# A change to a kernel

A Trainium2 kernel in Tile for eight cores. Each change is traced through the code before it is run; then its result is given, and at the end why.

## The inputs

From the reference program:

~~~python
kernel_name = 'mk_flamingo_gated_d1_seqx_r8_c419df'
~~~

The reference program's inputs, by name, type and shape, before any split over the cores:

~~~text
x: bfloat16 [8, 256, 128]
ctx_1024: bfloat16 [8, 512, 128]
g_xattn: bfloat16 [1]
g_ffn: bfloat16 [1]
L0_xattn_ln_gamma: bfloat16 [128]
L0_xattn_ln_beta: bfloat16 [128]
L0_xattn_w_q: bfloat16 [128, 1024]
L0_xattn_w_kv: bfloat16 [128, 2048]
L0_xattn_w_out: bfloat16 [1024, 128]
L0_xattn_b_out: bfloat16 [128]
L0_xattn_gate: bfloat16 [1]
L0_ffn_gate_w: bfloat16 [128, 8]
L0_ffn_w1: bfloat16 [8, 128, 512]
L0_ffn_w2: bfloat16 [8, 512, 128]
~~~

## The kernel

This version passes the check below.

~~~python
import math
from concourse import bass, mybir
from concourse.libnrt import PhysicalAddress, get_dma_mask_from_physical, logical_to_physical_core_id
_AX = ("core_a", "core_b", "hbm")
F32 = mybir.dt.float32
BF = mybir.dt.bfloat16
I32 = mybir.dt.int32
ACT = mybir.ActivationFunctionType
ALU = mybir.AluOpType
ENG = mybir.EngineType
X = mybir.AxisListType.X
def input_shard_spec():
    return {"x": (_AX, None, None), "ctx_1024": (_AX, None, None)}
def kernel(tc, ins, outs):
    nc = tc.nc
    out = outs[0]
    V, S, G, T = nc.vector, nc.scalar, nc.gpsimd, nc.tensor
    NP = 8
    CAP = 160.0
    EPS = 1e-5
    with (
        tc.manual_schedule(engines={ENG.PE, ENG.Activation, ENG.DVE}),
        tc.sbuf_pool(name="const", bufs=1) as cp,
        tc.sbuf_pool(name="work", bufs=3) as wp,
        tc.psum_pool(name="ps_j", bufs=4) as psj,
    ):
        S.preload_act_table_set("natural_log_exp_and_others")
        x_sb = cp.tile([128, 2, 128], BF, name="x_sb")
        ctx_sb = cp.tile([128, 4, 128], BF, name="ctx_sb")
        wqa = cp.tile([128, 256], BF, name="wqa")
        wqb = cp.tile([128, 768], BF, name="wqb")
        wka = cp.tile([128, 256], BF, name="wka")
        wkb = cp.tile([128, 768], BF, name="wkb")
        wv = cp.tile([128, 1024], BF, name="wv")
        wo = cp.tile([128, 8, 128], BF, name="wo")
        w1 = cp.tile([128, 8, 512], BF, name="w1")
        w2 = cp.tile([128, 8, 4, 128], BF, name="w2")
        gw = cp.tile([128, 8], BF, name="gw")
        gb = cp.tile([128, 2], BF, name="gb")
        bcol = cp.tile([128, 1], BF, name="bcol")
        gta = cp.tile([128, 2], BF, name="gta")
        gtf = cp.tile([128, 1], BF, name="gtf")
        nc.sync.dma_start(out=x_sb[:], in_=ins["x"][0].rearrange("(p q) d -> p q d", q=2))
        nc.scalar.dma_start(out=ctx_sb[:], in_=ins["ctx_1024"][0].rearrange("(p k) d -> p k d", k=4))
        nc.sync.dma_start(out=wka[:], in_=ins["L0_xattn_w_kv"][:, 0:256])
        nc.scalar.dma_start(out=gb[:, 0:1], in_=ins["L0_xattn_ln_gamma"][:].unsqueeze(1))
        nc.sync.dma_start(out=gb[:, 1:2], in_=ins["L0_xattn_ln_beta"][:].unsqueeze(1))
        nc.sync.dma_start(out=wqa[:], in_=ins["L0_xattn_w_q"][:, 0:256])
        nc.sync.dma_start(out=wv[:], in_=ins["L0_xattn_w_kv"][:, 1024:2048])
        nc.sync.dma_start(out=wkb[:], in_=ins["L0_xattn_w_kv"][:, 256:1024])
        nc.sync.dma_start(out=wqb[:], in_=ins["L0_xattn_w_q"][:, 256:1024])
        nc.sync.dma_start(out=wo[:], in_=ins["L0_xattn_w_out"].rearrange("(c p) d -> p c d", p=128))
        nc.sync.dma_start(out=w1[:], in_=ins["L0_ffn_w1"].rearrange("e d f -> d e f"))
        nc.sync.dma_start(out=w2[:], in_=ins["L0_ffn_w2"].rearrange("e (p c) d -> p e c d", c=4))
        ident = cp.tile([128, 128], BF, name="ident")
        tri = cp.tile([128, 128], BF, name="tri")
        ones = cp.tile([128, 256], BF, name="ones")
        onef = cp.tile([128, 1], F32, name="onef")
        gg = cp.tile([128, 18], BF, name="gg")
        gxg = cp.tile([128, 18], BF, name="gxg")
        gf = cp.tile([128, 9], F32, name="gf")
        gfx = cp.tile([128, 9], F32, name="gfx")
        bcc = cp.tile([128, 1], F32, name="bcc")
        bcb = cp.tile([128, 128], BF, name="bcb")
        warm = cp.tile([128, 512], BF, name="warm")
        wgt = cp.tile([128, 2, 8], F32, name="wgt")
        eps1 = cp.tile([128, 1], F32, name="eps1")
        eps2 = cp.tile([128, 1], F32, name="eps2")
        every = cp.tile([128, 8, 256], BF, name="every")
        allc = cp.tile([128, 8, 8], BF, name="allc")
        rmask = cp.tile([128, 8, 8], BF, name="rmask")
        vaug = cp.tile([128, 4, 16, 66], BF, name="vaug")
        V.memset(ones[:], 1.0)
        V.memset(warm[:], 0.0)
        V.memset(eps1[:], EPS)
        V.memset(eps2[:], EPS * EPS)
        V.memset(onef[:], 1.0)
        V.memset(vaug[:, :, :, 64:65], 1.0)
        V.memset(gf[:, 8:9], 1.0 / 128)
        G.dma_start(out=gta[:, 0:1], in_=ins["g_xattn"][:].partition_broadcast(128))
        G.dma_start(out=gta[:, 1:2], in_=ins["L0_xattn_gate"][:].partition_broadcast(128))
        G.affine_select(out=ident[:], in_=ones[:, 0:128], compare_op=ALU.is_equal, fill=0.0, base=0, pattern=[[-1, 128]], channel_multiplier=1)
        G.dma_start(out=bcol[:], in_=ins["L0_xattn_b_out"][:].unsqueeze(1))
        G.dma_start(out=gw[:], in_=ins["L0_ffn_gate_w"][:, :])
        G.dma_start(out=gtf[:], in_=ins["g_ffn"][:].partition_broadcast(128))
        pid = nc.partition_id()
        tabd = nc.inline_tensor(_rank_table(), name="rank_table")
        G.dma_start(out=rmask[:].rearrange("p r e -> p (r e)"), in_=tabd[bass.ds(pid, 1), :].rearrange("a b -> (a b)").partition_broadcast(128))
        def warmup(n, cols=512):
            d = psj.tile([128, 512], F32, name="wu", tag="pj")
            for i in range(n):
                T.matmul(d[:, 0:cols], ones[:, 0:128], warm[:, 0:cols], start=True, stop=True)
        warmup(5)
        ctxT = cp.tile([128, 512], BF, name="ctxT")
        tp = psj.tile([128, 4, 128], BF, name="tp", tag="pj")
        for k in range(4):
            T.transpose(tp[:, k, :], ctx_sb[:, k, :], ident[:])
        st = cp.tile([128, 2, 6], F32, name="st")
        mv = cp.tile([128, 2, 2], F32, name="mv")
        r1 = cp.tile([128, 2], F32, name="r1")
        xh = cp.tile([128, 2, 128], BF, name="xh")
        xc = cp.tile([128, 2, 128], BF, name="xc")
        for q in range(2):
            V.bn_stats(st[:, q, :], x_sb[:, q, :])
        for q in range(2):
            V.bn_aggr(mv[:, q, :], st[:, q, :])
        S.activation(r1[:], mv[:, :, 1], ACT.Ln, bias=eps2[:], scale=1.0 + EPS)
        S.activation(r1[:], r1[:], ACT.Exp, scale=-0.5)
        S.copy(ctxT[:], tp[:].rearrange("p a b -> p (a b)"))
        gbf = cp.tile([128, 2], F32, name="gbf")
        for q in range(2):
            V.tensor_scalar(xh[:, q, :], x_sb[:, q, :], mv[:, q, 0:1], r1[:, q:q + 1], op0=ALU.subtract, op1=ALU.mult)
        V.tensor_copy(gbf[:], gb[:])
        for q in range(2):
            G.tensor_scalar(xc[:, q, :], x_sb[:, q, :], mv[:, q, 0:1], None, op0=ALU.subtract)
        tga = cp.tile([128, 2], F32, name="tga")
        tgf = cp.tile([128, 1], F32, name="tgf")
        gx = cp.tile([128, 1], F32, name="gx")
        def tanh(dst, src):
            S.activation(dst[:], src[:], ACT.Exp, scale=2.0)
            S.activation(dst[:], dst[:], ACT.Ln, bias=onef[:])
            S.activation(dst[:], dst[:], ACT.Exp, scale=-1.0)
            G.tensor_scalar(dst[:], dst[:], -2.0, 1.0, op0=ALU.mult, op1=ALU.add)
        tanh(tga, gta)
        G.tensor_tensor(gx[:], tga[:, 0:1], tga[:, 1:2], op=ALU.mult)
        for q in range(2):
            ks = slice(q * 64, q * 64 + 64)
            G.affine_select(out=tri[ks].rearrange("p (a b) -> p a b", a=2), in_=ones[ks, 0:128].rearrange("p (a b) -> p a b", a=2), compare_op=ALU.is_ge, fill=0.0, base=-q, pattern=[[1, 2], [2, 64]], channel_multiplier=-2)
        G.iota(wgt[:], pattern=[[0, 2], [-1, 8]], base=8, channel_multiplier=0, allow_small_or_imprecise_dtypes=True)
        G.memset(allc[:], 0.0)
        wsa = cp.tile([128, 8, 64], F32, name="wsa")
        wsb = cp.tile([128, 8, 32], F32, name="wsb")
        woc = cp.tile([128, 8, 128], BF, name="woc")
        G.tensor_tensor(wsa[:], wo[:, :, 0:64], wo[:, :, 64:128], op=ALU.add)
        a, b, n = wsa, wsb, 32
        while n >= 1:
            G.tensor_tensor(b[:, :, 0:n], a[:, :, 0:n], a[:, :, n:2 * n], op=ALU.add)
            a, b, n = b, a, n // 2
        G.tensor_scalar(a[:, :, 0:1], a[:, :, 0:1], 1.0 / 128, None, op0=ALU.mult)
        wof = cp.tile([128, 8, 128], F32, name="wof")
        G.tensor_tensor(wof[:], wo[:], a[:, :, 0:1].to_broadcast([128, 8, 128]), op=ALU.subtract)
        G.tensor_scalar(woc[:], wof[:], gx[:], None, op0=ALU.mult)
        G.memset(every[:], 0.0)
        xT = cp.tile([128, 256], BF, name="xT")
        qT = cp.tile([128, NP, 256], BF, name="qT")
        kT = cp.tile([128, NP, 512], BF, name="kT")
        recall = cp.tile([128, NP, 2, 2, 1], F32, name="recall")
        aTall = cp.tile([128, NP, 2, 128], BF, name="aTall")
        x2 = cp.tile([128, 2, 128], F32, name="x2")
        xcT = cp.tile([128, 256], BF, name="xcT")
        xr = cp.tile([128, 256], BF, name="xr")
        woT = cp.tile([128, 8, 128], BF, name="woT")
        wgg = cp.tile([128, 8, 18], BF, name="wgg")
        pts, pvs, ats = {}, {}, {}
        def proj_k(p, ev=None):
            a = psj.tile([128, 512], F32, name="kq", tag="pj")
            w = wka[:, p * 128:(p + 1) * 128] if p < 2 else wkb[:, (p - 2) * 128:(p - 1) * 128]
            T.matmul(a[:], w, ctxT[:], start=True, stop=True)
            (ev or V.tensor_copy)(kT[:, p, :], a[:])
        def proj_q(p, n=2, ev=None):
            b = psj.tile([128, n, 256], F32, name="qq", tag="pj")
            for i in range(n):
                r = p + i
                w = wqa[:, r * 128:(r + 1) * 128] if r < 2 else wqb[:, (r - 2) * 128:(r - 1) * 128]
                T.matmul(b[:, i], w, xT[:], start=True, stop=True)
            (ev or V.tensor_copy)(qT[:, p:p + n, :], b[:])
        def proj_v(j, kk):
            a = psj.tile([128, 2, 4, 64], F32, name="vv", tag="pj")
            for i in range(2):
                k = kk * 2 + i
                T.matmul(a[:, i], ctxT[:, k * 128:(k + 1) * 128], wv[:, j * 256:j * 256 + 256], start=True, stop=True)
            V.tensor_copy(vaug[:, kk * 2:kk * 2 + 2, j * 4:j * 4 + 4, 0:64], a[:])
        with (
            tc.psum_pool(name="ps_s", bufs=2) as pss,
        ):
            def smm(p, kh):
                sc = pss.tile([128, 2, 2, 256], F32, name="sc", tag="sc")
                for i in range(2):
                    kc = kh * 2 + i
                    for h in range(2):
                        T.matmul(sc[:, h, i, :], kT[h * 64:h * 64 + 64, p, kc * 128:(kc + 1) * 128], qT[h * 64:h * 64 + 64, p, :], start=True, stop=True)
                pts[p, kh] = sc
            def sexp(p, kh):
                pt = wp.tile([128, 2, 2, 256], BF, name="pt", tag="pt", bufs=5)
                S.activation(pt[:], pts[p, kh][:], ACT.Exp, scale=0.125)
                pts[p, kh] = pt
            def smmh(p, hf):
                sc = pss.tile([128, 2, 4, 128], F32, name="sc", tag="sc")
                for kc in range(4):
                    for h in range(2):
                        T.matmul(sc[:, h, kc, :], kT[h * 64:h * 64 + 64, p, kc * 128:(kc + 1) * 128], qT[h * 64:h * 64 + 64, p, hf * 128:(hf + 1) * 128], start=True, stop=True)
                pt = wp.tile([128, 2, 4, 128], BF, name="pt", tag="pt", bufs=5)
                S.activation(pt[:], sc[:], ACT.Exp, scale=0.125)
                pts[p, hf] = pt
            def pvmmh(p, hf, pv=None, then=None):
                pv = psj.tile([128, 2, 65], F32, name="pv", tag="pj") if pv is None else pv
                for kc in range(4):
                    for h in range(2):
                        T.matmul(pv[:, h, :], pts[p, hf][:, h, kc, :], vaug[:, kc, 2 * p + h, 0:65], start=(kc == 0 and h == 0 and (hf == 1 or p == 6)), stop=(kc == 3), skip_group_check=True)
                if hf:
                    V.reciprocal(recall[:, p, hf], pv[:, :, 64:65])
                    if then:
                        then()
                    at = wp.tile([128, 2, 64], BF, name="ath", tag="ath", bufs=2)
                    V.tensor_tensor(at[:], pv[:, :, 0:64], recall[:, p, hf].to_broadcast([128, 2, 64]), op=ALU.mult)
                    ats[p, hf] = at[:]
            def pvmm(p, kh):
                if kh == 0:
                    pvs[p] = psj.tile([128, 2, 2, 65], F32, name="pv", tag="pj")
                pv, pt = pvs[p], pts[p, kh]
                for i in range(2):
                    kc = kh * 2 + i
                    for h in range(2):
                        for q in range(2):
                            first = kh == 0 and i == 0 and h == 0 and q == 0
                            T.matmul(pv[:, q, h, :], pt[:, h, i, q * 128:(q + 1) * 128], vaug[:, kc, 2 * p + h, 0:65], start=first, stop=(kc == 3), skip_group_check=True)
            def norm(p):
                pv = pvs[p]
                V.reciprocal(recall[:, p], pv[:, :, :, 64:65])
                at = wp.tile([128, 2, 2, 64], BF, name="at", tag="at")
                V.tensor_tensor(at[:], pv[:, :, :, 0:64], recall[:, p].to_broadcast([128, 2, 2, 64]), op=ALU.mult)
                ats[p] = at
            def outp(p, ev=None):
                at = ats[p]
                ta = psj.tile([128, 2, 128], BF, name="ta", tag="pj")
                for q in range(2):
                    T.transpose(ta[:, q, :], at[:, q, :, :].rearrange("p h d -> p (h d)"), ident[:])
                (ev or V.tensor_copy)(aTall[:, p], ta[:])
            def outT(opT, hf, p):
                if p < 0:
                    for q in range(2):
                        T.matmul(opT[:, q * 64:q * 64 + 64], xc[:, q, :], ident[:, hf * 64:hf * 64 + 64], start=(q == 0), stop=False, skip_group_check=True)
                else:
                    T.matmul(opT[:], woc[:, p, :], aTall[:, p, hf, :], start=False, stop=(p == NP - 1), skip_group_check=True)
            def evx(opT, hf):
                S.activation(xcT[:, hf * 128:(hf + 1) * 128], opT[:], ACT.Identity, bias=bcc[:])
            def logits(lg, p):
                for q in range(2):
                    if p < 0:
                        T.matmul(lg[:, q, :], bcb[:], gxg[:], start=(q == 0), stop=False, skip_group_check=True)
                        T.matmul(lg[:, q, :], xr[:, q * 128:(q + 1) * 128], gg[:], start=False, stop=False, skip_group_check=True)
                    else:
                        T.matmul(lg[:, q, :], aTall[:, p, q, :], wgg[:, p, :], start=False, stop=(p == NP - 1), skip_group_check=True)
            def small():
                gm = psj.tile([128, 9], F32, name="gm", tag="pj")
                T.matmul(gm[:, 0:8], ones[:, 0:128], gw[:], start=True, stop=True)
                T.matmul(gm[:, 8:9], ones[:, 0:128], bcol[:], start=True, stop=True)
                V.scalar_tensor_tensor(gf[:, 0:8], gm[:, 0:8], -1.0 / 128, gw[:], op0=ALU.mult, op1=ALU.add)
                V.scalar_tensor_tensor(bcc[:], gm[:, 8:9], -1.0 / 128, bcol[:], op0=ALU.mult, op1=ALU.add)
                G.tensor_copy(gg[:, 0:9], gf[:])
                G.tensor_tensor(gg[:, 9:18], gf[:], gg[:, 0:9], op=ALU.subtract)
                G.tensor_scalar(gfx[:], gf[:], gx[:], None, op0=ALU.mult)
                G.tensor_copy(gxg[:, 0:9], gfx[:])
                G.tensor_tensor(gxg[:, 9:18], gfx[:], gxg[:, 0:9], op=ALU.subtract)
                G.tensor_scalar(bcc[:], bcc[:], gx[:], None, op0=ALU.mult)
                G.tensor_copy(bcb[:], bcol[:].to_broadcast([128, 128]))
            warmup(1)
            tx = psj.tile([128, 2, 128], BF, name="tx", tag="pj")
            for q in range(2):
                T.transpose(tx[:, q, :], xh[:, q, :], ident[:])
            V.tensor_scalar(xT[:].rearrange("p (h q j) -> p q h j", h=2, q=2), tx[:].rearrange("p q (h j) -> p q h j", h=2), gbf[:, 0:1], gbf[:, 1:2], op0=ALU.mult, op1=ALU.add)
            proj_k(0, S.copy)
            txr = pss.tile([128, 2, 128], BF, name="txr", tag="sc")
            for q in range(2):
                T.transpose(txr[:, q, :], x_sb[:, q, :], ident[:])
            S.copy(xr[:].rearrange("p (h q j) -> p q h j", h=2, q=2), txr[:].rearrange("p q (h j) -> p q h j", h=2))
            proj_q(0, 1)
            proj_k(1, None)
            smm(0, 0)
            sexp(0, 0)
            proj_q(1, 1)
            proj_v(0, 0)
            smm(0, 1)
            sexp(0, 1)
            proj_v(0, 1)
            proj_k(2)
            small()
            def wot(i, ev=None):
                tw = psj.tile([128, 4, 128], BF, name="tw", tag="pj")
                for c in range(4):
                    T.transpose(tw[:, c, :], wo[:, i * 4 + c, :], ident[:])
                (ev or V.tensor_copy)(woT[:, i * 4:i * 4 + 4, :], tw[:])
            def wog(wp_):
                for c in range(8):
                    T.matmul(wp_[:, c, :], woT[:, c, :], gxg[:], start=(c == 0), stop=True, skip_group_check=True)
                wf = cp.tile([128, 8, 9], F32, name="wf")
                V.tensor_reduce(wf[:], wp_[:].rearrange("p c (h e) -> p c e h", h=2), axis=X, op=ALU.add)
                V.tensor_copy(wgg[:, :, 0:9], wf[:])
                G.tensor_tensor(wgg[:, :, 9:18], wf[:], wgg[:, :, 0:9], op=ALU.subtract)
            before = {1: [lambda: proj_k(4)], 2: [lambda: proj_k(5)], 3: [lambda: proj_k(6)], 4: [lambda: proj_k(7)]}
            after = {
                0: [lambda: proj_v(1, 0), lambda: proj_k(3), lambda: proj_q(3, 1, S.copy)],
                1: [lambda: proj_v(1, 1), lambda: proj_q(4, 1, S.copy)],
                2: [lambda: proj_v(2, 0), lambda: proj_q(5, 1, S.copy)],
                3: [lambda: proj_v(2, 1), lambda: proj_q(6, 2)],
                4: [lambda: proj_v(3, 0)],
            }
            for p in range(NP - 3):
                smm(p + 1, 0)
                sexp(p + 1, 0)
                smm(p + 1, 1)
                if p == 0:
                    proj_q(2, 1)
                sexp(p + 1, 1)
                if p > 0:
                    outp(p - 1)
                for f in before.get(p, []):
                    f()
                pvmm(p, 0)
                pvmm(p, 1)
                norm(p)
                for f in after.get(p, []):
                    f()
            smmh(6, 0)
            smmh(7, 0)
            wot(0)
            outp(4)
            proj_v(3, 1)
            smmh(6, 1)
            pvmm(5, 0)
            pvmm(5, 1)
            norm(5)
            smmh(7, 1)
            pv0 = psj.tile([128, 2, 2, 65], F32, name="pv0", tag="pj")
            pvmmh(6, 0, pv0[:, 0])
            pvmmh(7, 0, pv0[:, 1])
            V.reciprocal(recall[:, 6:8, 0], pv0[:, :, :, 64:65])
            at0 = cp.tile([128, 2, 2, 64], BF, name="at0")
            V.tensor_tensor(at0[:], pv0[:, :, :, 0:64], recall[:, 6:8, 0].to_broadcast([128, 2, 2, 64]), op=ALU.mult)
            for i in range(2):
                ats[6 + i, 0] = at0[:, i]
            outp(5, S.copy)
            wot(1, S.copy)
        with (
            tc.psum_pool(name="ps_h", bufs=3) as psh,
            tc.psum_pool(name="ps_y", bufs=1) as psy,
        ):
            hts, hbs, yts = {}, {}, {}
            def mm1(s):
                q, e = divmod(s, 8)
                for c in range(4):
                    T.matmul(hts[s][:, c, :], w1[:, e, c::4], xm[:, e, :] if q else xcT[:, 0:128], start=True, stop=True)
            def relu(s):
                S.activation(hbs[s][:], hts[s][:], ACT.Relu)
            def ffn1(s, act=True):
                hts[s] = psh.tile([128, 4, 128], F32, name="h", tag="h")
                hbs[s] = wp.tile([128, 4, 128], BF, name="hb", tag="hb", bufs=6)
                mm1(s)
                if act:
                    relu(s)
            def turn(hf):
                ta = psj.tile([128, 2, 128], BF, name="ta", tag="pj")
                for i in range(2):
                    T.transpose(ta[:, i, :], ats[6 + i, hf].rearrange("p h d -> p (h d)"), ident[:])
                V.tensor_copy(aTall[:, 6:8, hf, :], ta[:])
            xm = cp.tile([128, 8, 128], BF, name="xm")
            g1 = cp.tile([128, NP * 4], F32, name="g1")
            g2 = cp.tile([128, NP * 4], F32, name="g2")
            good = cp.tile([128, 1], F32, name="good")
            ngood = cp.tile([1, 1], I32, name="ngood")
            rcf = recall[:].rearrange("p a b c d -> p (a b c d)")
            opT0 = psj.tile([128, 128], F32, name="opT", tag="pj")
            for i in range(-1, 5):
                outT(opT0, 0, i)
            turn(0)
            outT(opT0, 0, 5)
            pvmmh(6, 1)
            pvmmh(7, 1, None, lambda: V.tensor_scalar(g1[:], rcf, 1e-30, None, op0=ALU.is_ge))
            for i in range(6, NP):
                outT(opT0, 0, i)
            evx(opT0, 0)
            tanh(tgf, gtf)
            wp_ = psh.tile([128, 8, 18], F32, name="wp_", tag="h")
            V.scalar_tensor_tensor(g2[:], rcf, 1e30, g1[:], op0=ALU.is_le, op1=ALU.mult, accum_out=good[:])
            wog(wp_)
            opT1 = psj.tile([128, 128], F32, name="opT", tag="pj")
            for i in range(-1, 6):
                outT(opT1, 1, i)
            ffn1(0)
            turn(1)
            gp = psy.tile([1, 1], F32, name="gp", tag="yp")
            T.matmul(gp[:], good[:], onef[:], start=True, stop=True)
            V.tensor_copy(ngood[:], gp[:])
            ffn1(1)
            for i in range(6, NP):
                outT(opT1, 1, i)
            V.tensor_scalar(xcT[:, 128:256], opT1[:], bcc[:], None, op0=ALU.add)
            lg = psj.tile([128, 2, 18], F32, name="lg", tag="pj")
            logits(lg, -1)
            flag = nc.values_load(ngood[:], min_val=0, max_val=128 * NP * 4, skip_runtime_bounds_check_because="the value is only compared, never used as an address")
            for i in range(NP):
                logits(lg, i)
            opTs = [opT0, opT1]
            with tc.If(flag < 128 * NP * 4):
                for hf in range(2):
                    outT(opTs[hf], hf, -1)
                logits(lg, -1)
                _exact_attention(tc, nc, cp, psy, NP, qT, kT, vaug, ident, aTall, woc, wgg, opTs, lg)
                for hf in range(2):
                    evx(opTs[hf], hf)
                for s in range(2):
                    mm1(s)
                    relu(s)
            ffn1(2)
            st2 = cp.tile([128, 2, 6], F32, name="st2")
            mv2 = cp.tile([128, 2, 2], F32, name="mv2")
            r2 = cp.tile([128, 2], F32, name="r2")
            lv = cp.tile([128, 2], F32, name="lv")
            lgs = cp.tile([128, 2, 9], F32, name="lgs")
            mx = cp.tile([128, 2, 1], F32, name="mx")
            ls = cp.tile([128, 2, 8], F32, name="ls")
            eq = cp.tile([128, 2, 8], F32, name="eq")
            m2 = cp.tile([128, 2, 1], F32, name="m2")
            oh = cp.tile([128, 2, 8], BF, name="oh")
            ohf = cp.tile([128, 2, 8], F32, name="ohf")
            cnt = cp.tile([128, 8], BF, name="cnt")
            om = cp.tile([128, 8, 8], F32, name="om")
            off = cp.tile([128, 1, 8], F32, name="off")
            lr = cp.tile([128, 2, 8], F32, name="lr")
            pe = cp.tile([128, 2, 8], F32, name="pe")
            pr = cp.tile([128, 2], F32, name="pr")
            rt = cp.tile([128, 2], F32, name="rt")
            rs = cp.tile([128, 2], F32, name="rs")
            lw = cp.tile([128, 2], F32, name="lw")
            ps_ = cp.tile([128, 2, 8], F32, name="ps_")
            pos = cp.tile([128, 2, 1], F32, name="pos")
            wt = cp.tile([128, 2], F32, name="wt")
            yacc = cp.tile([128, 1, 128], F32, name="yacc")
            y = cp.tile([128, 2, 128], BF, name="y")
            NS = 16
            def ffn2(s):
                e = s % 8
                if s == 0:
                    yts[0] = psy.tile([128, 4, 128], F32, name="yp", tag="yp")
                elif s == 8:
                    yts[2] = psj.tile([128, 128], F32, name="yj", tag="pj")
                elif s == 4:
                    yts[1] = psj.tile([128, 4, 128], F32, name="yj", tag="pj")
                dst = yts[s // 4][:, s % 4, :] if s < 8 else yts[2][:]
                for c in range(4):
                    T.matmul(dst, hbs[s][:, c, :], w2[:, e, c, :], start=(c == 0 and s in (0, 4, 8)), stop=(c == 3), skip_group_check=True)
            def masked_out(t):
                z = wp.tile([128, 4, 128], BF, name="z", tag="z", bufs=2)
                V.tensor_tensor(z[:], yts[t][:], ohf[:, 0, t * 4:t * 4 + 4].unsqueeze(2).to_broadcast([128, 4, 128]), op=ALU.mult)
                return z
            tx2 = psj.tile([128, 2, 128], BF, name="tx2", tag="pj")
            for q in range(2):
                T.transpose(tx2[:, q, :], xcT[:, q * 128:(q + 1) * 128], ident[:])
            V.tensor_reduce(lgs[:], lg[:].rearrange("p q (h e) -> p q e h", h=2), axis=X, op=ALU.add)
            V.reduce_max(mx[:], lgs[:, :, 0:8], axis=X)
            V.tensor_tensor(ls[:], lgs[:, :, 0:8], mx[:].to_broadcast([128, 2, 8]), op=ALU.subtract)
            V.scalar_tensor_tensor(eq[:], ls[:], 0.0, wgt[:], op0=ALU.is_ge, op1=ALU.mult)
            V.reduce_max(m2[:], eq[:], axis=X)
            V.tensor_tensor(oh[:], wgt[:], m2[:].to_broadcast([128, 2, 8]), op=ALU.is_equal)
            V.bn_stats(st2[:, 0, :], tx2[:, 0, :])
            V.tensor_tensor(ohf[:], wgt[:], m2[:].to_broadcast([128, 2, 8]), op=ALU.is_equal)
            V.bn_stats(st2[:, 1, :], tx2[:, 1, :])
            V.bn_aggr(mv2[:, 0, :], st2[:, 0, :])
            V.bn_aggr(mv2[:, 1, :], st2[:, 1, :])
            ffn2(0)
            ffn1(3)
            ffn2(1)
            ffn1(4)
            cn = psj.tile([128, 8], F32, name="cn", tag="pj")
            for q in range(2):
                T.matmul(cn[:], ones[:, 0:128], oh[:, q, :], start=(q == 0), stop=(q == 1))
            V.tensor_copy(cnt[:], cn[:])
            mks = []
            def masks(b):
                mk = psj.tile([128, 4, 128], F32, name="mk", tag="pj")
                for e in range(4):
                    T.matmul(mk[:, e, :], oh[:, 1, b * 4 + e:b * 4 + e + 1].to_broadcast([128, 128]), ident[:], start=(e == 0), stop=(e == 3), skip_group_check=True)
                mks.append(mk)
            def masked(b):
                V.tensor_tensor(xm[:, b * 4:b * 4 + 4, :], mks[b][:], xcT[:, 128:256].unsqueeze(1).to_broadcast([128, 4, 128]), op=ALU.mult)
            masks(0)
            masked(0)
            for q in range(2):
                V.tensor_scalar(x2[:, q, :], tx2[:, q, :], lgs[:, q, 8:9], None, op0=ALU.add)
            with tc.collective(replica_groups=[list(range(8))], shared_outs=[allc[:]], sems=1) as cc:
                inc = cc.remote_dma_broadcast_einops(allc[:], cnt[:], remote_sem=cc.sems[0], repeat="R p c -> S p R c")
                cc.wait_inc(cc.sems[0], inc, acquire=[allc[:]])
            ffn2(2)
            S.activation(lv[:], mv2[:, :, 1], ACT.Ln, bias=eps1[:])
            S.activation(r2[:], lv[:], ACT.Exp, scale=-0.5)
            G.tensor_tensor(lr[:], ls[:], r2[:].unsqueeze(2).to_broadcast([128, 2, 8]), op=ALU.mult)
            G.tensor_scalar(rt[:], r2[:], tgf[:], None, op0=ALU.mult)
            ffn1(5)
            ffn2(3)
            cu = psj.tile([128, 2, 8], F32, name="cu", tag="pj")
            for q in range(2):
                T.matmul(cu[:, q, :], tri[:], oh[:, q, :], start=(q == 0), stop=False, skip_group_check=True)
            T.matmul(cu[:, 1, :], ones[:, 0:128], oh[:, 0, :], start=False, stop=True, skip_group_check=True)
            ffn1(6)
            S.activation(pe[:], lr[:], ACT.Exp)
            V.tensor_tensor(om[:], allc[:], rmask[:], op=ALU.mult)
            V.tensor_reduce(off[:, 0, :], om[:].rearrange("p r e -> p e r"), axis=X, op=ALU.add)
            for s in range(7, NS):
                ffn1(s)
                if s == 7:
                    masks(1)
                    masked(1)
                    V.tensor_tensor(ps_[:], cu[:], off[:].to_broadcast([128, 2, 8]), op=ALU.add)
                    V.reduce_sum(pr[:].unsqueeze(2), pe[:], axis=X)
                    V.tensor_tensor(ps_[:], ps_[:], ohf[:], op=ALU.mult)
                    V.reciprocal(rs[:], pr[:])
                    z0 = masked_out(0)
                    V.tensor_tensor(lw[:], rs[:], rt[:], op=ALU.mult)
                    V.reduce_sum(pos[:], ps_[:], axis=X)
                    V.tensor_tensor(z0[:, 0:2], z0[:, 0:2], z0[:, 2:4], op=ALU.add)
                    V.scalar_tensor_tensor(wt[:], pos[:, :, 0], CAP, lw[:], op0=ALU.is_le, op1=ALU.mult)
                    V.tensor_tensor(z0[:, 0], z0[:, 0], z0[:, 1], op=ALU.add)
                ffn2(s - 3)
                if s == 10:
                    z1 = masked_out(1)
                    V.scalar_tensor_tensor(yacc[:, 0, :], z0[:, 0], wt[:, 0:1], x2[:, 0, :], op0=ALU.mult, op1=ALU.add)
                    V.tensor_tensor(z1[:, 0:2], z1[:, 0:2], z1[:, 2:4], op=ALU.add)
                    V.tensor_tensor(z1[:, 0], z1[:, 0], z1[:, 1], op=ALU.add)
                    V.scalar_tensor_tensor(y[:, 0, :], z1[:, 0], wt[:, 0:1], yacc[:, 0, :], op0=ALU.mult, op1=ALU.add)
            for s in range(NS - 3, NS):
                ffn2(s)
            V.scalar_tensor_tensor(y[:, 1, :], yts[2][:], wt[:, 1:2], x2[:, 1, :], op0=ALU.mult, op1=ALU.add)
        with tc.collective(replica_groups=[list(range(8))], shared_outs=[every[:]], sems=2) as cc:
            for hf in range(2):
                hs = slice(hf * 64, hf * 64 + 64)
                for arm in tc.SwitchCoreId([mybir.EngineType.Pool], n=128):
                    r = arm.logical % 8
                    dst = logical_to_physical_core_id(arm.logical - r)
                    pa = PhysicalAddress.from_phys(dst)
                    mask = get_dma_mask_from_physical(int(arm) % 128, dst)
                    for q in range(2):
                        cc.remote_dma(every[hs, r, q * 128:(q + 1) * 128], y[q * 64:q * 64 + 64, hf, :], remote_sem=cc.sems[hf], pid=pa.pnc, routing_id=pa.rid, dma_engine_mask=mask)
                    if r == 0:
                        total = 0
                        for rr in range(8):
                            src = logical_to_physical_core_id(arm.logical + rr)
                            total += 2 * bin(get_dma_mask_from_physical(src, dst)).count("1")
                        cc.wait_inc(cc.sems[hf], total, acquire=[every[hs]])
                nc.sync.dma_start(out=out[:, hf * 128:(hf + 1) * 128, :].rearrange("r (p q) d -> p r (q d)", q=2), in_=every[hs])
def _exact_attention(tc, nc, cp, pss, NP, qT, kT, vaug, ident, aTall, woc, wgg, opTs, lg):
    V, S, T = nc.vector, nc.scalar, nc.tensor
    kp = cp.tile([128, 512], BF, name="f_kp")
    qp = cp.tile([128, 256], BF, name="f_qp")
    vp = cp.tile([128, 4, 2, 66], BF, name="f_vp")
    at = cp.tile([128, 2, 2, 64], BF, name="f_at")
    mx = cp.tile([128, 1], F32, name="f_mx")
    rl = cp.tile([128, 1], F32, name="f_rl")
    pf = cp.tile([128, 4, 128], BF, name="f_pf")
    pT = cp.tile([128, 4, 128], BF, name="f_pT")
    tas = cp.tile([128, 2, 128], BF, name="f_tas")
    wop = cp.tile([128, 128], BF, name="f_wop")
    wgp = cp.tile([128, 18], BF, name="f_wgp")
    with tc.For_i(0, NP) as i:
        V.tensor_copy(kp[:], kT[:, bass.ds(i, 1), :].rearrange("p a b -> p (a b)"))
        V.tensor_copy(qp[:], qT[:, bass.ds(i, 1), :].rearrange("p a b -> p (a b)"))
        V.tensor_copy(vp[:, :, :, 0:65], vaug[:, :, bass.ds(i * 2, 2), 0:65])
        for q in range(2):
            for h in range(2):
                hs = slice(h * 64, h * 64 + 64)
                sc = pss.tile([128, 512], F32, name="f_sc", tag="yp")
                T.matmul(sc[:], qp[hs, q * 128:(q + 1) * 128], kp[hs, :], start=True, stop=True)
                V.reduce_max(mx[:], sc[:], axis=X)
                V.tensor_scalar_mul(mx[:], mx[:], -0.125)
                S.activation(pf[:].rearrange("p a b -> p (a b)"), sc[:], ACT.Exp, bias=mx[:], scale=0.125)
                tp = pss.tile([128, 4, 128], BF, name="f_tp", tag="yp")
                for k in range(4):
                    T.transpose(tp[:, k, :], pf[:, k, :], ident[:])
                V.tensor_copy(pT[:], tp[:])
                pv = pss.tile([128, 65], F32, name="f_pv", tag="yp")
                for k in range(4):
                    T.matmul(pv[:], pT[:, k, :], vp[:, k, h, 0:65], start=(k == 0), stop=(k == 3))
                V.reciprocal(rl[:], pv[:, 64:65])
                V.tensor_scalar(at[:, q, h, :], pv[:, 0:64], rl[:], None, op0=ALU.mult)
        ta = pss.tile([128, 2, 128], BF, name="f_ta", tag="yp")
        for q in range(2):
            T.transpose(ta[:, q, :], at[:, q, :, :].rearrange("p h d -> p (h d)"), ident[:])
        V.tensor_copy(tas[:], ta[:])
        V.tensor_copy(aTall[:, bass.ds(i, 1), :, :].rearrange("p a b c -> p (a b) c"), tas[:])
        V.tensor_copy(wop[:], woc[:, bass.ds(i, 1), :].rearrange("p a b -> p (a b)"))
        V.tensor_copy(wgp[:], wgg[:, bass.ds(i, 1), :].rearrange("p a b -> p (a b)"))
        for q in range(2):
            T.matmul(opTs[q][:], wop[:], tas[:, q, :], start=False, stop=True, skip_group_check=True)
            T.matmul(lg[:, q, :], tas[:, q, :], wgp[:], start=False, stop=True, skip_group_check=True)
def _rank_table():
    import ml_dtypes
    import numpy as np
    t = np.zeros((8, 64), ml_dtypes.bfloat16)
    for r in range(8):
        t[r, : r * 8] = 1.0
    return t
~~~

## The check

Each version is built for the chip and then run in the instruction-level simulator with its race detector on. The run must end, and the outputs must be finite and agree with the reference within bounds. A version can fail by a data race, a semaphore race, a deadlock, NaN or inf, wrong values, a read of memory that it has not written, or a refusal by the build. The simulator fills memory that was never written with NaN and refuses most reads of bytes that still belong to an earlier tile. Tile gives a tile its slot at its first write; tiles of one tag take their slots in the order in which the code first writes them, while other ready work may be reordered; a deadlock over slots is found when the kernel is built.

## Change 1, to the kernel above

~~~diff
--- before.py
+++ after.py
@@ -128,6 +128,8 @@
             G.affine_select(out=tri[ks].rearrange("p (a b) -> p a b", a=2), in_=ones[ks, 0:128].rearrange("p (a b) -> p a b", a=2), compare_op=ALU.is_ge, fill=0.0, base=-q, pattern=[[1, 2], [2, 64]], channel_multiplier=-2)
         G.iota(wgt[:], pattern=[[0, 2], [-1, 8]], base=8, channel_multiplier=0, allow_small_or_imprecise_dtypes=True)
         G.memset(allc[:], 0.0)
+        sel = cp.tile([128, 8, 128], BF, name="sel")
+        G.affine_select(out=sel[:].rearrange("p (a b) m -> p a b m", a=2), in_=ones[:, 0:128].unsqueeze(1).unsqueeze(1).to_broadcast([128, 2, 4, 128]), compare_op=ALU.is_equal, fill=0.0, base=0, pattern=[[-4, 2], [-33, 4], [0, 128]], channel_multiplier=1)
         wsa = cp.tile([128, 8, 64], F32, name="wsa")
         wsb = cp.tile([128, 8, 32], F32, name="wsb")
         woc = cp.tile([128, 8, 128], BF, name="woc")
@@ -452,6 +454,8 @@
             V.scalar_tensor_tensor(eq[:], ls[:], 0.0, wgt[:], op0=ALU.is_ge, op1=ALU.mult)
             V.reduce_max(m2[:], eq[:], axis=X)
             V.tensor_tensor(oh[:], wgt[:], m2[:].to_broadcast([128, 2, 8]), op=ALU.is_equal)
+            oh16 = cp.tile([128, 16, 8], BF, name="oh16")
+            V.tensor_tensor(oh16[:], wgt[:, 1:2, :].to_broadcast([128, 16, 8]), m2[:, 1:2, :].to_broadcast([128, 16, 8]), op=ALU.is_equal)
             V.bn_stats(st2[:, 0, :], tx2[:, 0, :])
             V.tensor_tensor(ohf[:], wgt[:], m2[:].to_broadcast([128, 2, 8]), op=ALU.is_equal)
             V.bn_stats(st2[:, 1, :], tx2[:, 1, :])
@@ -465,16 +469,19 @@
             for q in range(2):
                 T.matmul(cn[:], ones[:, 0:128], oh[:, q, :], start=(q == 0), stop=(q == 1))
             V.tensor_copy(cnt[:], cn[:])
+            oT = psj.tile([128, 128], F32, name="oT", tag="pj")
+            T.matmul(oT[:], oh16[:].rearrange("p a b -> p (a b)"), ident[:], start=True, stop=True)
+            ohT = cp.tile([128, 128], BF, name="ohT")
+            V.tensor_copy(ohT[:], oT[:])
             mks = []
             def masks(b):
                 mk = psj.tile([128, 4, 128], F32, name="mk", tag="pj")
                 for e in range(4):
-                    T.matmul(mk[:, e, :], oh[:, 1, b * 4 + e:b * 4 + e + 1].to_broadcast([128, 128]), ident[:], start=(e == 0), stop=(e == 3), skip_group_check=True)
+                    rows = slice(e * 32, e * 32 + 32)
+                    T.matmul(mk[:, e, :], sel[rows, b * 4 + e, :], ohT[rows, :], start=(e == 0), stop=(e == 3), skip_group_check=True, tile_position=(e * 32, 0))
                 mks.append(mk)
             def masked(b):
                 V.tensor_tensor(xm[:, b * 4:b * 4 + 4, :], mks[b][:], xcT[:, 128:256].unsqueeze(1).to_broadcast([128, 4, 128]), op=ALU.mult)
-            masks(0)
-            masked(0)
             for q in range(2):
                 V.tensor_scalar(x2[:, q, :], tx2[:, q, :], lgs[:, q, 8:9], None, op0=ALU.add)
             with tc.collective(replica_groups=[list(range(8))], shared_outs=[allc[:]], sems=1) as cc:
@@ -486,6 +493,8 @@
             G.tensor_tensor(lr[:], ls[:], r2[:].unsqueeze(2).to_broadcast([128, 2, 8]), op=ALU.mult)
             G.tensor_scalar(rt[:], r2[:], tgf[:], None, op0=ALU.mult)
             ffn1(5)
+            masks(0)
+            masked(0)
             ffn2(3)
             cu = psj.tile([128, 2, 8], F32, name="cu", tag="pj")
             for q in range(2):
~~~

### Trace

1. Hunks in order.
 - Setup: new `sel` [128,8,128] BF (2048 B per partition), filled by a GpSimd `affine_select` from `ones`.
 - Routing: new `oh16` [128,16,8] BF, written by VectorE from `wgt` and `m2`.
 - After `cnt`: new PSUM tile `oT` (tag pj), one matmul, and its copy to `ohT` [128,128] BF.
 - `masks`: operands become 32-row slices of `sel` and `ohT`, with `tile_position=(e * 32, 0)`.
 - `masks(0)` and `masked(0)` move from before the `x2` writes to after `ffn1(5)`.

2. Is `sel` right? The predicate is p - 4a - 33b == 0, so the only one in block a*4+b is at row p = 4a+33b.
 - a=0, b=0 gives row 0; a=1, b=0 gives row 4; a=1, b=3 gives row 103.
 - For e=b the slice is 32e..32e+31, and the row inside it is e+4a, between 0 and 7. Every selected row falls inside its slice.
 - The source is `ones[:, 0:128]` broadcast, written by `V.memset(ones[:], 1.0)`. Output and input are SBUF, legal for GpSimd, and the fill covers all of `sel`.

3. Is `ohT` the transposed one-hot? `oh16` repeats the q=1 one-hot 16 times, so flat column 8g+j means expert j.
 - `T.matmul(oT[:], oh16..., ident[:], start=True, stop=True)` gives `oT[c, token]` = one-hot of expert c mod 8. Zeros and ones are exact in BF.
 - Slice row 32e+e+4a has c mod 8 = e+4a, and `masks(b)` with b=a wants expert 4b+e. First case: b=0, e=0, row 0, expert 0. Middle: b=0, e=2, row 66, expert 2. Last: b=1, e=3, row 103, expert 7. The values agree with the old broadcast form.
 - `ohT` is written whole by `V.tensor_copy(ohT[:], oT[:])` before the matmuls read it.

4. Does the move leave `xm` unread too early? `mm1(s)` reads `xm[:, e, :]` only for q=1, from s=8. `masked(0)` comes before the loop, and `masked(1)` is written in the s==7 trip, before `ffn1(8)`. Experts 0..3 and 4..7 are both written first. Closed.

5. Can tag pj deadlock with four slots? The late order is `opT0`, `opT1`, `lg`, `tx2`, `cn`, `oT`, mk0, `cu`, mk1, then the `yj` tiles.
 - `cn` and `oT` can take the slots of the two opTs, whose last uses are in or before the If.
 - mk0 can follow `lg`, read by the `lgs` reduce; `cu` can follow `tx2`, whose last reader `x2` now precedes `masked(0)` on VectorE.
 - mk1 and the first `yj` need `cn`, `oT` or mk0, with readers `cnt`, `ohT` and `masked(0)`, all earlier. No cycle appears.

6. Are the four mask matmuls safe against each other? `mk` is [128,4,128] F32: 4*128*4 = 2048 bytes per partition, exactly one bank. e=0 writes bytes 0..511, e=1 512..1023, e=3 1536..2047, each on all 128 partitions, hence in all four quadrants.
 - Before, each matmul had K=128 and used the whole array, so they followed each other.
 - Now e=0 uses array rows 0-31, e=1 rows 32-63, e=2 rows 64-95, e=3 rows 96-127: four different row tiles. The Trainium skill's TensorE page says such tiles run concurrently, starting about 4 ns apart.
 - Each streams 128 columns, so their writes overlap in time.

7. Does anything order those writes? All four sit on the tensor queue, with no semaphore or other engine between them. The Trainium skill's PSUM page says different row tiles may not access one PSUM bank at the same time, that software must synchronise them, and that such writes into one bank × quadrant raise the collision error; disjoint columns do not excuse it. Queue order alone gives no protection across row tiles of one tiling mode.
 - Compare `smm`: heads h=0 and h=1 use rows 0-63 and 64-127, but `sc[:, h, ...]` spans 2*256*4 = 2048 bytes per head, so each row tile has its own bank. `smmh` has the same layout, with 4*128*4 bytes per head. The new loop loses that separation.
 - The e=0 `start` clears bits over the same bank while e=1 may be writing, one more dependence on an order that is not held.

8. Remaining operands: start partitions 0/32/64/96 match the tile positions, and both operands share them. Output starts at partition 0, matching column 0. The `oh16` compare uses broadcast SBUF inputs from partition 0. Nothing is refused on the printed lines.

9. Weighing: values, slots and ordering of `xm` close. The fault left is four concurrent row tiles writing one bank in `masks(0)`, met on every run that gets there, and again in `masks(1)`. The forecast is a PSUM bank conflict; the residue of doubt is whether the detector models row tiles.

Verdict before the run: it fails with a data race (chance of passing: 12 in 100).

### Result

The version failed with a data race.

~~~text
concourse.bass_interp.WorkerRaceCondition: Worker process crashed during simulation: 1 (exit code 1), 2 (exit code 1), 3 (exit code 1), 4 (exit code 1), 5 (exit code 1), 6 (exit code 1), 7 (exit code 1), 8 (exit code 1)
Worker 1 raised bass_rust.PsumBankConflict: PSUM bank conflict (core 0): PE WRITE(mk_1011) and the earlier PE WRITE(mk_1011) both use PSUM bank 2, partitions 0-31, and nothing orders them: the earlier instruction is PE instruction #741 and engine PE is only synchronized with PE instructions through #723. PSUM collision: two Tensor Engine matmuls from different row tiles (stationary operands at SBUF partitions 0 and 32, tiling mode 32x128) write the same PSUM bank quadrant (partitions 0-127 and 0-127) without ordering. The PE array runs different row tiles of one tiling mode concurrently; on tr [cut]
Prior Instruction I-1012 :  PE Matmult wait:S[DVE_88]>=109 out=[dt.float32@mk_1011_set:[[512, 128], [1, 128]]] in=[dt.bfloat16@ohT_987_set:[[128, 32], [1, 128]], dt.bfloat16@sel_214_set:[[1024, 32], [1, 128]]] start_tensor_calc=True stop_tensor_calc=False tile_size=(32, 128) tile_position=(0, 0) ldweights=False  layer=timed_kernel
Current Instruction I-1013 :  PE Matmult out=[dt.float32@mk_1011_set+128:[[512, 128], [1, 128]]] in=[dt.bfloat16@ohT_987_set+4096:[[128, 32], [1, 128]], dt.bfloat16@sel_214_set+32896:[[1024, 32], [1, 128]]] start_tensor_calc=False stop_tensor_calc=False tile_size=(32, 128) tile_position=(32, 0) ldweights=False  layer=timed_kernel
Prior Instruction Traceback:
File "kernel.py", line 496, in kernel
masks(0)
File "kernel.py", line 481, in masks
T.matmul(mk[:, e, :], sel[rows, b * 4 + e, :], ohT[rows, :], start=(e == 0), stop=(e == 3), skip_group_check=True, tile_position=(e * 32, 0))
~~~

## Why change 1 failed

Another version passed the same check. Against the failing version (the hunks that bear on the fault; 3 others are left out):

~~~diff
--- before.py
+++ after.py
@@ -469,21 +465,16 @@
             for q in range(2):
                 T.matmul(cn[:], ones[:, 0:128], oh[:, q, :], start=(q == 0), stop=(q == 1))
             V.tensor_copy(cnt[:], cn[:])
-            oT = psj.tile([128, 128], F32, name="oT", tag="pj")
-            T.matmul(oT[:], oh16[:].rearrange("p a b -> p (a b)"), ident[:], start=True, stop=True)
-            ohT = cp.tile([128, 128], BF, name="ohT")
-            V.tensor_copy(ohT[:], oT[:])
-            mks = []
-            def masks(b):
-                mk = psj.tile([128, 4, 128], F32, name="mk", tag="pj")
-                for e in range(4):
-                    rows = slice(e * 32, e * 32 + 32)
-                    T.matmul(mk[:, e, :], sel[rows, b * 4 + e, :], ohT[rows, :], start=(e == 0), stop=(e == 3), skip_group_check=True, tile_position=(e * 32, 0))
-                mks.append(mk)
-            def masked(b):
-                V.tensor_tensor(xm[:, b * 4:b * 4 + 4, :], mks[b][:], xcT[:, 128:256].unsqueeze(1).to_broadcast([128, 4, 128]), op=ALU.mult)
+            mks = [psj.tile([128, 8, 64], F32, name="mk", tag="pj") for _ in range(2)]
+            for e in range(8):
+                for g in range(2):
+                    gs = slice(g * 64, g * 64 + 64)
+                    T.matmul(mks[g][:, e, :], oh[gs, 1, e:e + 1].to_broadcast([64, 128]), ident[gs, gs], start=(e == 0), stop=(e == 7), skip_group_check=True)
             for q in range(2):
                 V.tensor_scalar(x2[:, q, :], tx2[:, q, :], lgs[:, q, 8:9], None, op0=ALU.add)
+            for g in range(2):
+                gs = slice(g * 64, g * 64 + 64)
+                V.tensor_tensor(xm[:, :, gs], mks[g][:], xcT[:, 128 + g * 64:192 + g * 64].unsqueeze(1).to_broadcast([128, 8, 64]), op=ALU.mult)
             with tc.collective(replica_groups=[list(range(8))], shared_outs=[allc[:]], sems=1) as cc:
                 inc = cc.remote_dma_broadcast_einops(allc[:], cnt[:], remote_sem=cc.sems[0], repeat="R p c -> S p R c")
                 cc.wait_inc(cc.sems[0], inc, acquire=[allc[:]])
~~~

The new `masks` loop slices both operands with `rows = slice(e * 32, e * 32 + 32)` and passes `tile_position=(e * 32, 0)`, so its four matmuls sit in four different row tiles of the array. All four write `mk`, [128,4,128] F32: 4*128*4 = 2048 bytes per partition, exactly one PSUM bank, on all 128 partitions. The e=0 matmul (I-1012) waits on VectorE. The e=1 matmul (I-1013) follows with no wait, and PE is synchronized only through #723 while the earlier one is #741. The message therefore names these two writes, from stationary partitions 0 and 32, in bank 2.

The deciding rule is in the PSUM skill page and the message alike: different row tiles of one tiling mode may not write one bank × quadrant at the same time, and software must order them. Disjoint columns do not help.

The repair allocates two `mk` tiles, one per 64-row half g. Each is 8*64*4 = 2048 bytes, and `mks[g]` receives matmuls from row tile g only. Concurrent row tiles then write different banks, which is a cure. The original loop used full 128-row operands, hence one row tile.

A chip would be harmed: the skill page measured error 1004 for such writes at four or more fp32 columns, and here there are 128. This kernel's own chip run is not run.

The trace in hindsight. The forecast was right. Steps 6 and 7 decided it, with the right cause: four row tiles, one 2048-byte bank, no ordering between them. Steps 2 and 3 recount correctly, for example row 103 = 4+33*3 and 103 mod 8 = 7. Step 5's list leaves out the `ta` and `pv` tiles of tag pj first written between `opT0` and `lg`; the passing kernel has the same tiles there.

The result settles the doubt in step 9, "whether the detector models row tiles": it does, and it stops at the first pair, e=0 and e=1. The slot argument of step 5 agrees with the build having produced a program. The values of steps 2 and 3 were never compared with the reference, and the `masks(1)` recurrence was not reached. Step 7's side question about `start` clearing bits was not tested separately.

To carry over. When a matmul with full-height operands is split into row slices with different tile positions, check that each row tile's output has its own PSUM bank; disjoint columns of one bank and queue order do not protect it.
